# Dense accumulator banks lent to the slot ring: two-part dense sum, five-bank ring, later second gate block and re-timed placement

A Trainium2 kernel in raw Bass, reviewed for correctness before it was run.

## The reference

~~~python
import numpy as np
import jax
import jax.numpy as jnp
def _softmax(x, axis=-1):
    return jax.nn.softmax(x, axis=axis)
def _gelu(x):
    return jax.nn.gelu(x, approximate=True)
def _silu(x):
    return jax.nn.silu(x)
def _sigmoid(x):
    return jax.nn.sigmoid(x)
def _layernorm(x, axis=-1, eps=1e-05):
    m = jnp.mean(x, axis=axis, keepdims=True)
    v = jnp.var(x, axis=axis, keepdims=True)
    return (x - m) / jnp.sqrt(v + eps)
def _scatter_add(tgt, idx, src, axis=0):
    return tgt.at[idx].add(src)
def _segment_sum(src, seg, n):
    return jax.ops.segment_sum(src, seg, n)
kernel_name = 'mk_recurrent_d1_jaxref_r8_36ad3b'
def setup_inputs(seed: int=0):
    np.random.seed(seed)
    _w = jnp.asarray
    def _L0_attn_setup():
        import jax, jax.numpy as jnp
        import numpy as np
        ROPE_DIM = 64
        GN_GROUPS = 32
        GN_CHANNELS = 256
        GN_EPS = 1e-05
        def rope_rotate(x):
            T = x.shape[-2]
            inv_freq = 1.0 / 10000.0 ** (jnp.arange(0, ROPE_DIM, 2, dtype=jnp.float32) / ROPE_DIM)
            freqs = jnp.arange(T, dtype=jnp.float32)[:, None] * inv_freq[None, :]
            freqs = jnp.repeat(freqs, 2, axis=-1)
            cos, sin = (jnp.cos(freqs), jnp.sin(freqs))
            xr = x[..., :ROPE_DIM]
            x1, x2 = (xr[..., 0::2], xr[..., 1::2])
            rot = jnp.stack((-x2, x1), axis=-1).reshape(xr.shape)
            xr = xr * cos + rot * sin
            return jnp.concatenate([xr, x[..., ROPE_DIM:]], axis=-1)
        def group_norm_rows(x2d, weight, bias):
            N, Cc = x2d.shape
            xg = x2d.reshape(N, GN_GROUPS, Cc // GN_GROUPS)
            mu = xg.mean(-1, keepdims=True)
            var = xg.var(-1, keepdims=True)
            xn = ((xg - mu) * jax.lax.rsqrt(var + GN_EPS)).reshape(N, Cc)
            return xn * weight + bias
        def _reference_tuple_inner(X, S_n, W_Q, hh_b, gn_weight, gn_bias):
            B, T, _ = X.shape
            Q = jax.nn.relu(rope_rotate(X @ W_Q))
            H = jnp.tanh(Q + hh_b)
            C = H.shape[-1]
            out = group_norm_rows(H.reshape(-1, C), gn_weight, gn_bias).reshape(B, T, C)
            out = jnp.swapaxes(out, -2, -1).reshape(B, T, C)
            return (out, S_n)
        key = jax.random.key(seed)
        ks = jax.random.split(key, 4)
        B, T, I, C = (2, 512, 256, 256)
        X = jax.random.normal(ks[0], (B, T, I), dtype=jnp.float32)
        S_n = jnp.zeros((B, C), dtype=jnp.float32)
        W_Q = jax.random.normal(ks[1], (I, C), dtype=jnp.float32) / I
        hh_b = jax.random.normal(ks[2], (C,), dtype=jnp.float32) * 0.02
        gn_weight = jnp.ones((C,), dtype=jnp.float32)
        gn_bias = jnp.zeros((C,), dtype=jnp.float32)
        return {'X': X, 'S_n': S_n, 'W_Q': W_Q, 'hh_b': hh_b, 'gn_weight': gn_weight, 'gn_bias': gn_bias}
    _L0_attn_in = _L0_attn_setup()
    def _L0_ffn_setup():
        import jax, jax.numpy as jnp
        import numpy as np
        D = 256
        M = 128
        E = 32
        K = 6
        G = 8
        KG = 4
        SH = 256
        SCALE = 2.5
        def _route(xf, Wr, br):
            T = xf.shape[0]
            s = jax.nn.sigmoid(xf @ Wr.T + br)
            sg = s.reshape(T, G, E // G)
            group_w = jax.lax.top_k(sg, 2)[0].sum(-1)
            top_g = jax.lax.top_k(group_w, KG)[1]
            gmask = jnp.zeros((T, G), bool).at[jnp.arange(T)[:, None], top_g].set(True)
            masked = jnp.where(gmask[:, :, None], sg, 0.0).reshape(T, E)
            idx = jax.lax.top_k(masked, K)[1]
            w = jnp.take_along_axis(s, idx, axis=1)
            w = w / (w.sum(-1, keepdims=True) + 1e-20)
            return (idx, w * SCALE)
        key = jax.random.key(seed)
        ks = jax.random.split(key, 7)
        w = 0.02
        return {'hidden_tensor': jax.random.normal(ks[0], (2, 256, D), dtype=jnp.float32), 'Wr': jax.random.normal(ks[1], (E, D), dtype=jnp.float32) * w, 'br': jax.random.normal(ks[2], (E,), dtype=jnp.float32) * w, 'W1': jax.random.normal(ks[3], (E, M, D), dtype=jnp.float32) * w, 'W2': jax.random.normal(ks[4], (E, D, M), dtype=jnp.float32) * w, 'Ws1': jax.random.normal(ks[5], (SH, D), dtype=jnp.float32) * w, 'Ws2': jax.random.normal(ks[6], (D, SH), dtype=jnp.float32) * w}
    _L0_ffn_in = _L0_ffn_setup()
    _d = {'L0_attn_X': _L0_attn_in['X'], 'L0_attn_S_n': _L0_attn_in['S_n'], 'L0_attn_W_Q': _L0_attn_in['W_Q'], 'L0_attn_hh_b': _L0_attn_in['hh_b'], 'L0_attn_gn_weight': _L0_attn_in['gn_weight'], 'L0_attn_gn_bias': _L0_attn_in['gn_bias'], 'L0_ffn_Wr': _L0_ffn_in['Wr'], 'L0_ffn_br': _L0_ffn_in['br'], 'L0_ffn_W1': _L0_ffn_in['W1'], 'L0_ffn_W2': _L0_ffn_in['W2'], 'L0_ffn_Ws1': _L0_ffn_in['Ws1'], 'L0_ffn_Ws2': _L0_ffn_in['Ws2']}
    _x0 = _d['L0_attn_X']
    _d['L0_attn_X'] = jax.random.normal(jax.random.fold_in(jax.random.key(seed), 1), (2, 1024, 256), dtype=_x0.dtype)
    del _x0
    return _d
def reference(L0_attn_X, L0_attn_S_n, L0_attn_W_Q, L0_attn_hh_b, L0_attn_gn_weight, L0_attn_gn_bias, L0_ffn_Wr, L0_ffn_br, L0_ffn_W1, L0_ffn_W2, L0_ffn_Ws1, L0_ffn_Ws2):
    def _L0_attn_ref(X, S_n, W_Q, hh_b, gn_weight, gn_bias):
        import jax, jax.numpy as jnp
        import numpy as np
        ROPE_DIM = 64
        GN_GROUPS = 32
        GN_CHANNELS = 256
        GN_EPS = 1e-05
        def rope_rotate(x):
            T = x.shape[-2]
            inv_freq = 1.0 / 10000.0 ** (jnp.arange(0, ROPE_DIM, 2, dtype=jnp.float32) / ROPE_DIM)
            freqs = jnp.arange(T, dtype=jnp.float32)[:, None] * inv_freq[None, :]
            freqs = jnp.repeat(freqs, 2, axis=-1)
            cos, sin = (jnp.cos(freqs), jnp.sin(freqs))
            xr = x[..., :ROPE_DIM]
            x1, x2 = (xr[..., 0::2], xr[..., 1::2])
            rot = jnp.stack((-x2, x1), axis=-1).reshape(xr.shape)
            xr = xr * cos + rot * sin
            return jnp.concatenate([xr, x[..., ROPE_DIM:]], axis=-1)
        def group_norm_rows(x2d, weight, bias):
            N, Cc = x2d.shape
            xg = x2d.reshape(N, GN_GROUPS, Cc // GN_GROUPS)
            mu = xg.mean(-1, keepdims=True)
            var = xg.var(-1, keepdims=True)
            xn = ((xg - mu) * jax.lax.rsqrt(var + GN_EPS)).reshape(N, Cc)
            return xn * weight + bias
        def _reference_tuple_inner(X, S_n, W_Q, hh_b, gn_weight, gn_bias):
            B, T, _ = X.shape
            Q = jax.nn.relu(rope_rotate(X @ W_Q))
            H = jnp.tanh(Q + hh_b)
            C = H.shape[-1]
            out = group_norm_rows(H.reshape(-1, C), gn_weight, gn_bias).reshape(B, T, C)
            out = jnp.swapaxes(out, -2, -1).reshape(B, T, C)
            return (out, S_n)
        return _reference_tuple_inner(X, S_n, W_Q, hh_b, gn_weight, gn_bias)[0]
    def _L0_ffn_ref(hidden_tensor, Wr, br, W1, W2, Ws1, Ws2):
        import jax, jax.numpy as jnp
        import numpy as np
        D = 256
        M = 128
        E = 32
        K = 6
        G = 8
        KG = 4
        SH = 256
        SCALE = 2.5
        def _route(xf, Wr, br):
            T = xf.shape[0]
            s = jax.nn.sigmoid(xf @ Wr.T + br)
            sg = s.reshape(T, G, E // G)
            group_w = jax.lax.top_k(sg, 2)[0].sum(-1)
            top_g = jax.lax.top_k(group_w, KG)[1]
            gmask = jnp.zeros((T, G), bool).at[jnp.arange(T)[:, None], top_g].set(True)
            masked = jnp.where(gmask[:, :, None], sg, 0.0).reshape(T, E)
            idx = jax.lax.top_k(masked, K)[1]
            w = jnp.take_along_axis(s, idx, axis=1)
            w = w / (w.sum(-1, keepdims=True) + 1e-20)
            return (idx, w * SCALE)
        B, Tlen, C = hidden_tensor.shape
        xf = hidden_tensor.reshape(-1, C).astype(jnp.float32)
        T = xf.shape[0]
        idx, w = _route(xf, Wr, br)
        gate = jnp.zeros((T, E), w.dtype).at[jnp.arange(T)[:, None], idx].add(w)
        def step(acc, ew):
            w1, w2, g = ew
            h = jnp.square(jax.nn.relu(xf @ w1.T)) @ w2.T
            return (acc + g[:, None] * h, None)
        acc, _ = jax.lax.scan(step, jnp.zeros_like(xf), (W1, W2, gate.T))
        moe_out = acc.reshape(B, Tlen, C).astype(hidden_tensor.dtype)
        shared = jnp.square(jax.nn.relu(hidden_tensor @ Ws1.T)) @ Ws2.T
        return shared + moe_out
    x = L0_attn_X
    xn = _layernorm(x, axis=-1)
    s = _L0_attn_ref(xn, L0_attn_S_n, L0_attn_W_Q, L0_attn_hh_b, L0_attn_gn_weight, L0_attn_gn_bias)
    g = _silu(_L0_ffn_ref(xn, L0_ffn_Wr, L0_ffn_br, L0_ffn_W1, L0_ffn_W2, L0_ffn_Ws1, L0_ffn_Ws2))
    x = x + s * g
    return x
_drawn_inputs = setup_inputs
def setup_inputs(seed=0):
    import zlib
    import numpy as np
    out = dict(_drawn_inputs(seed))
    spreads = {'L0_attn_S_n': (0.0, 0.1), 'L0_attn_gn_weight': (1.0, 0.6), 'L0_attn_gn_bias': (0.0, 0.8)}
    factors = {'L0_attn_hh_b': 3.891,
     'L0_ffn_Wr': 4.16,
     'L0_ffn_br': 8.0,
     'L0_ffn_W1': 4.098,
     'L0_ffn_W2': 3.728,
     'L0_ffn_Ws1': 2.942,
     'L0_ffn_Ws2': 2.667}
    for name, (base, spread) in spreads.items():
        noise = np.random.default_rng([zlib.crc32(name.encode()), seed]).standard_normal(out[name].shape)
        drawn = base * np.exp(spread * noise) if base else spread * noise
        out[name] = jnp.asarray(drawn.astype(out[name].dtype))
    for name, factor in factors.items():
        out[name] = (out[name] * factor).astype(out[name].dtype)
    return out
~~~

## The kernel before

This version passed the check below.

Parts that the change does not touch are left out, as marked.

~~~python
import numpy as np
import concourse.bass as bass
from concourse import mybir
from contextlib import ExitStack
ALU = mybir.AluOpType
ACT = mybir.ActivationFunctionType
AX = mybir.AxisListType
PE_ONLY = [mybir.EngineType.PE]
F32 = mybir.dt.float32
F16 = mybir.dt.float16
I32 = mybir.dt.int32
P = 128
B, T, D = 2, 1024, 256
KC = D // P
E, M = 32, 128
SH = 256
NS = SH // M
N = NS + E
G, EG = 8, E // 8
KG, K = 4, 6
NT = B * T // P
J = 4
NCH = NT // J
CH = J * P
NG, GW = 32, 8
ROPE = 64
DENSE = (4, 1, 0, 0)
BLOCKS = [c for c in range(NCH) if DENSE[c]]
# ... lines 29 to 31 left out
ROUTED = [j for c in range(NCH) for j in routed_tiles(c)]
NR = len(ROUTED)
ROUTED_CHUNKS = [c for c in range(NCH) if len(routed_tiles(c))]
# ... lines 35 to 38 left out
PAIRS = NT // 2
TILES = (K * P * NR + E * (P - 1)) // P
GROUPS = (TILES + J - 1) // J
tiles_of = lambda g: range(g * J, min((g + 1) * J, TILES))
AT = TILES + TILES % 2
WSTEP = 2
WSTEPS = N // WSTEP
WRING = 9
POOL_STEPS = 11
SCALED = 1
W2STEP = 4
W2STEPS = -(-N // W2STEP)
XRING = 8
TRING = 8
HP = 2
HRING = 4
YRING = 6
KRING = 6
AHEAD = 5
OHRING = 4
GRING = 3
LEAD = 10
ADDS = (12, 5)
W_SCALE = 64.0
WQ_SCALE = 256.0
WR_SCALE = 64.0
LOW, HIGH = 0, 1
SCALE = 2.5
MARK = 4.0
NONE = -1.0
MAGIC = 0x5F3759DF
NEWTON = 3
HALF = 4
# ... lines 72 to 78 left out
def build(nc, x, w1, w2, wr, br, wq, hh_b, gn, cos, sin, consts, out, xtab, ytab, gtab):
    with ExitStack() as ctx:
        def sb(name, shape, dt=F32):
            return ctx.enter_context(nc.sbuf_tensor(name, shape, dt))
        def bank(name, shape, dt=F32):
            return ctx.enter_context(nc.psum_tensor(name, shape, dt))
        def sem(name):
            return ctx.enter_context(nc.semaphore(name))
# ... lines 87 to 177 left out
        xt = xgt[:, XRING * D:(XRING + TRING) * D].bitcast(F16).rearrange("p (a k h r) -> p a k h r", k=KC, h=2, r=P)
        hots = xgt[:, :].bitcast(F16)
        one_a = hots[:, 0:OHRING * K * AT].rearrange("p (s k r) -> p s k r", k=K, r=AT)
        one_b = hots[:, OHRING * K * P:2 * OHRING * K * P].rearrange("p (s k r) -> p s k r", k=K, r=P)
        wq_sb = xgt[:, OHRING * K * P:OHRING * K * P + KC * D].rearrange("p (k d) -> p k d", d=D)
        spare = xgt[:, OHRING * K * P + KC * D:OHRING * K * P + KC * D + AT]
        xb = xgt[:, :].rearrange("p (j d) -> p j d", d=D)
        hf = sb("hf", [P, HRING, CH])
        hp = bank("hp", [P, HP, CH])
        rot = bank("rot", [P, 3, 2, D])
        dp = bank("dp", [P, 2, 2, D])
        bp = bank("bp", [P, 2, D])
        flat = lambda b: rot[:, b].rearrange("p a d -> p (a d)")
        turned_x = lambda b: flat(b).bitcast(F16).rearrange("p (h k t r) -> p h k t r", h=2, k=KC, t=2)
        turned_words = lambda b: rot[:, b].rearrange("p t (k r) -> p t k r", r=P)
        halves = lambda b: flat(b).bitcast(F16).rearrange("p (c r h) -> p c h r", r=P, h=2)
        flat_q = bp[:, :, :].rearrange("p a d -> p (a d)")
        prefix = flat(2)
        x_landed = [sem(f"x_landed{c}") for c in range(NCH)]
        consts_landed = sem("consts_landed")
# ... lines 198 to 245 left out
        l1_done = sem("l1_done")
        relu_act = sem("relu_act")
        relu_dve = sem("relu_dve")
        squared = sem("squared")
        l2_done = sem("l2_done")
        shared_out = sem("shared_out")
        y_out = sem("y_out")
        y_act = sem("y_act")
        sum_done = sem("sum_done")
        sum_out = sem("sum_out")
        q_ready = sem("q_ready")
        hpre_ready = sem("hpre_ready")
        hh_ready = sem("hh_ready")
        hd_ready = sem("hd_ready")
        hsq_ready = sem("hsq_ready")
        hnorm_ready = sem("hnorm_ready")
        st_ready = sem("st_ready")
        sm_ready = sem("sm_ready")
        yk_used = sem("yk_used")
        tz_ready = sem("tz_ready")
        rows_ready = sem("rows_ready")
        UNITS, EARLY = units()
        NU = len(UNITS)
# ... lines 269 to 282 left out
                leaves[k] = pairs_of(routed_tiles(i))
        exits = [(k, h) for k in sorted(leaves) for h in range(len(leaves[k]))]
        exit_no = {kh: n for n, kh in enumerate(exits)}
        slot_exits = [kh for kh in exits if UNITS[kh[0]][0] == "slots"]
        store_no = {kh: v for v, kh in enumerate(slot_exits)}
        exit_by_act = lambda k, h: h == 1 and UNITS[k][1] % 2 == 1 and len(leaves[k]) > 1
        y_act_before = lambda v: sum(exit_by_act(*kh) for kh in slot_exits[:v])
        shared_no = {kh: v for v, kh in enumerate(kh for kh in exits if kh not in store_no)}
        sums = [(c, h) for c in BLOCKS for h in range(len(pairs_of(dense_tiles(c))))]
        last_of = {c: unit_at[("dense", c, experts_at(c)[-1])] for c in BLOCKS}
        COUNT_AT = EARLY - 3
        HOT_AT = EARLY
        PLACE_AT = HOT_AT + 1
        HOT_PAIRS = pairs_of(range(NR))
        PLACED = PLACE_AT + len(HOT_PAIRS)
        GATES_AT = [4, PLACED - 1][0:len(BLOCKS)]
        FIRST_SLOTS = EARLY + LEAD
        Q_AT = lambda p: FIRST_SLOTS - 1 + 3 * p
        ROT_AT = lambda p: Q_AT(p) + 1
        BIAS_AT = lambda p: Q_AT(p) + 2
        MEAN_AT = lambda p: Q_AT(p) + 3
        VAR_AT = lambda p: Q_AT(p) + 4
        ROOT_AT = lambda h: VAR_AT(HALF * h + HALF - 1) + 1
        NORM_AT = lambda p: ROOT_AT(p // HALF) + NEWTON + p % HALF
        TURN_AT = lambda p: BIAS_AT(PAIRS - 1) + 1 + 2 * p
        SM_AT = lambda p: TURN_AT(p) + 1
        WK_AT = lambda i: FIRST_SLOTS + 3 + i
        WEIGH_AT = lambda c: PLACED + 4 + c
# ... lines 311 to 313 left out
        LAST = unit_at[("slots", GROUPS - 1, 0)]
        ADD_AT = LAST + 4
# ... lines 316 to 322 left out
        FINISH = sorted(range(NT), key=sums_at)
# ... lines 324 to 327 left out
        END = after + 2
        assert adds_by(END - 1) == NR * K
        AGAIN = sorted(range(NCH), key=lambda c: min(finish_at[j] for j in tiles_in(c)))
# ... lines 331 to 334 left out
        by_act = lambda k: k < EARLY
        def wait_relu(engine, k):
            if by_act(k):
                engine.wait_ge(relu_act, k + 1)
            else:
                engine.wait_ge(relu_dve, k + 1 - EARLY)
        def wait_split(engine, s):
            if s < POOL_STEPS:
                engine.wait_ge(wlo_pool, s + 1)
            else:
                engine.wait_ge(wlo_dve, s - POOL_STEPS + 1)
        def wait_y(engine, v):
            if exit_by_act(*slot_exits[v]):
                engine.wait_ge(y_act, y_act_before(v + 1))
            else:
                engine.wait_ge(y_out, v + 1 - y_act_before(v + 1))
        left_at = lambda i: i + (1 if i == LAST else 2)
        leaving = lambda k: [i for i in (k - 2, k - 1) if i in leaves and UNITS[i][0] == "slots" and left_at(i) == k]
        uses = []
        for k in range(NU + 2):
            if k + 1 in leaves and UNITS[k + 1][0] == "slots" and len(leaves[k + 1]) > 1:
                uses.append(("turn", k + 1, 1))
            uses += [("leave", i, 0) for i in leaving(k) if i != LAST]
            if k + 2 in leaves and UNITS[k + 2][0] == "slots":
                uses.append(("turn", k + 2, 0))
            uses += [("leave", i, h) for i in leaving(k) for h in range(i != LAST, len(leaves[i]))]
        use_no = {use: n for n, use in enumerate(uses)}
        bank_of = {use: n % 3 for n, use in enumerate(uses)}
        def wait_bank(engine, *use):
            n = use_no[use]
            if n < 3:
                engine.wait_ge(shared_out, len(shared_no))
                engine.wait_ge(eoff_ready, 1)
                engine.wait_ge(gt_ready, len(BLOCKS))
            else:
                what, k, h = uses[n - 3]
                if what == "turn":
                    engine.wait_ge(xt_copied, leaves[k][h][-1] + 1)
                else:
                    wait_y(engine, store_no[k, h])
        @block.sync
        def _(sp):
            def load_x(c):
                sp.dma_start(xs[:, c * J:(c + 1) * J, :], x_chunk(x, c)).then_inc(x_landed[c], 16)
            def load_w1(s):
                if s >= WRING:
                    wait_split(sp, s - WRING)
                at = s * WSTEP * D
                sp.dma_start(wst[:, s % WRING, :, :].rearrange("p a w -> p (a w)"), w1[:, at:at + WSTEP * D])\
# ... lines 384 to 393 left out
            def store_gates(b):
                w = P * DENSE[BLOCKS[b]]
                sp.wait_ge(gt_ready, b + 1)
                sp.dma_start(gtab[b, :, 0:w], gt[:, 0:w]).then_inc(gt_stored, 16)
                sp.wait_ge(gt_stored, 16 * (b + 1))
            def load_gate(n):
                if n >= GRING:
# ... lines 401 to 452 left out
            W_LOADS = {EARLY: 15, EARLY + 1: 16}
# ... lines 454 to 477 left out
        def _(pool):
# ... lines 479 to 491 left out
            def low_w(s):
                pool.wait_ge(whi_ready, s + 1)
                nc.gpsimd.tensor_tensor(wlo[:, s * WSTEP:(s + 1) * WSTEP, :], wst[:, s % WRING, :, :],
                                        whi[:, s * WSTEP:(s + 1) * WSTEP, :], ALU.subtract).then_inc(wlo_pool, 1)
            def gate_root(b):
                c = BLOCKS[b]
                pool.wait_ge(gate_ready, b + 1)
# ... lines 499 to 519 left out
            scale_w(0)
            low_x(1)
            row_rstd(3)
            low_w(0)
            low_x(2)
            low_x(3)
            gate_root(0)
            for s in range(1, POOL_STEPS):
                low_w(s)
                if s == POOL_STEPS - 3:
                    for b in range(1, len(BLOCKS)):
                        gate_root(b)
            pool.wait_ge(ids_ready, 1)
            pool.wait_ge(xtab_stored, 16 * len(ROUTED_CHUNKS))
            for a in range(TILES):
                if a >= XRING:
                    pool.wait_ge(t_done, a - XRING + 1)
                nc.gpsimd.indirect_dma_start(xg[:, a % XRING, :], None, xtab,
                                             bass.IndirectOffsetOnAxis(ids[:, a:a + 1], 0))\
                  .then_inc(xg_landed[a % XRING], 16)
            for s in range(YRING):
                pool.wait_ge(y_stored[s], 16 * len(range(s, len(slot_exits), YRING)))
            pool.wait_ge(wlo_dve, WSTEPS - POOL_STEPS)
            for n in range(NR * K):
                if n >= AHEAD:
                    pool.wait_ge(yk_used, n - AHEAD + 1)
                nc.gpsimd.indirect_dma_start(yk[:, n % KRING, :], None, ytab,
                                             bass.IndirectOffsetOnAxis(slot[:, n // K, n % K:n % K + 1], 0))\
                  .then_inc(yk_landed[n % KRING], 16)
        @block.scalar
        def _(act):
            def normalise(j):
                act.wait_ge(rstd_ready, j // J + 1)
                if j >= J:
                    act.wait_ge(xlo_ready, j - J + 1)
                nc.scalar.activation(xn[:, j % J, :], xs[:, j, :], ACT.Identity, scale=rstd[:, j:j + 1],
                                     bias=shift[:, j:j + 1]).then_inc(xn_ready, 1)
            def high_x(j):
                act.wait_ge(xn_ready, j + 1)
                nc.scalar.activation(xn16[:, j, :, HIGH], xn[:, j % J, :], ACT.Copy).then_inc(xhi_ready, 1)
            def copy_x(i):
                act.wait_ge(xt_ready, i + 1)
                nc.scalar.activation(xh[:, :, :, 2 * i * P:(2 * i + 2) * P].rearrange("p h k r -> p (h k) r"),
                                     turned_x(i % 2).rearrange("p h k t r -> p (h k) (t r)"), ACT.Copy).then_inc(xh_ready, 1)
            def high_w(s):
                own = whi[:, s * WSTEP:(s + 1) * WSTEP, :]
                act.wait_ge(w_landed[s % WRING], 16 * (s // WRING + 1))
                if s < SCALED:
                    act.wait_ge(w_scaled, s + 1)
                    nc.scalar.activation(own, wst[:, s % WRING, :, :], ACT.Copy).then_inc(whi_ready, 1)
                elif s < POOL_STEPS:
                    nc.scalar.activation(wst[:, s % WRING, :, :], wst[:, s % WRING, :, :], ACT.Copy, scale=W_SCALE)
                    act.drain()
                    nc.scalar.activation(own, wst[:, s % WRING, :, :], ACT.Copy).then_inc(whi_ready, 1)
                else:
                    nc.scalar.activation(own, wst[:, s % WRING, :, :], ACT.Copy, scale=W_SCALE).then_inc(whi_ready, 1)
# ... lines 576 to 592 left out
            def square(k):
                wait_relu(act, k)
                nc.scalar.activation(hf[:, k % HRING, 0:width(k)], hf[:, k % HRING, 0:width(k)], ACT.Square,
                                     scale=1.0 / W_SCALE if UNITS[k][2] < NS and UNITS[k][0] != "slots" else 1.0).then_inc(squared, 1)
            def rows_hot(i):
                act.wait_ge(one_made, i + 1)
                nc.scalar.activation(one_a[:, i % OHRING], one_a[:, i % OHRING], ACT.Copy,
                                     scale=row_id[:, ROUTED[i]:ROUTED[i] + 1]).then_inc(one_ready, 1)
            def copy_slots(k, h):
                own = leaves[k][h]
                act.wait_ge(t_done, own[-1] + 1)
                if own[0] >= TRING:
                    act.wait_ge(l1_done, unit_at[("slots", (own[0] - TRING) // J, 0)] + 1)
                at = own[0] % TRING
                nc.scalar.activation(xt[:, at:at + len(own), :, :, :].rearrange("p a k h r -> p (a k) h r"),
                                     halves(bank_of["turn", k, h])[:, 0:len(own) * KC, :, :], ACT.Copy)\
                  .then_inc(xt_copied, len(own))
            def leave_shared(k):
                for h, own in enumerate(leaves[k]):
                    act.wait_ge(l2_done, exit_no[k, h] + 1)
                    nc.scalar.activation(acc[:, own[0]:own[-1] + 1, :], rot[:, h, 0:len(own), :], ACT.Copy)\
                      .then_inc(shared_out, 1)
            def leave_slots(k, h):
                own, v = leaves[k][h], store_no[k, h]
                act.wait_ge(l2_done, exit_no[k, h] + 1)
                if v >= YRING:
                    act.wait_ge(y_stored[v % YRING], 16 * (v // YRING))
                nc.scalar.activation(ysb[:, v % YRING, 0:len(own), :], rot[:, bank_of["leave", k, h], 0:len(own), :],
                                     ACT.Copy).then_inc(y_act, 1)
            def leave_sum(c):
                act.wait_ge(sum_done, BLOCKS.index(c) + 1)
                for h, own in enumerate(pairs_of(dense_tiles(c))):
                    nc.scalar.activation(acc[:, own[0]:own[-1] + 1, :], dp[:, h, 0:len(own), :], ACT.Copy)\
                      .then_inc(sum_out, 1)
            def silu_sum(j):
                f = FINISH.index(j)
                if j in ROUTED:
                    act.wait_ge(yk_used, K * (ROUTED.index(j) + 1))
                else:
                    act.wait_ge(sum_out, 1 + sums.index((j // J, j % J // 2)))
                if f >= 2:
                    act.wait_ge(rows_ready, f - 1)
                nc.scalar.activation(tz[:, f % 2, :], acc[:, j, :], ACT.Silu).then_inc(tz_ready, 1)
            def leave_shared_of(k):
                if k in leaves and UNITS[k][0] == "shared":
                    leave_shared(k)
            def split_x(tiles):
                for n, j in enumerate(tiles):
                    normalise(j)
                    if n:
                        high_x(j - 1)
                high_x(tiles[-1])
            act.wait_ge(consts_landed, 16 * 3)
            nc.scalar.activation(id16[:, :], ident, ACT.Copy)
            nc.scalar.activation(brhi[:, :], br_sb[:, :], ACT.Copy, scale=WR_SCALE)
            nc.scalar.activation(wrhi[:, :, :], wr_sb[:, :, :], ACT.Copy, scale=WR_SCALE).then_inc(consts_ready, 1)
            split_x(tiles_in(0))
            copy_x(0)
# ... lines 651 to 672 left out
            nc.scalar.activation(incl16[:, :], cst[0:E, 3 * P + NT:3 * P + NT + E], ACT.Copy)
            nc.scalar.activation(iota16[:, :], iota, ACT.Copy).then_inc(consts_ready, 1)
            high_w(1)
            HIGH_W = {3: (2, 3), 4: (4,), 5: (5, 6), 6: (7,), 8: (8,), 9: (9, 10), 10: (11,), 11: (12,), 12: (13,),
# ... lines 677 to 684 left out
            for k in range(EARLY, END):
# ... lines 686 to 695 left out
                    square(k)
                if k + 2 < NU and UNITS[k + 2][0] == "slots":
                    copy_slots(k + 2, 0)
                leave_shared_of(k - 2)
                for b in range(1, len(BLOCKS)):
                    if k == GATES_AT[b]:
                        copy_gates(b)
                for s in HIGH_W.get(k, ()):
                    high_w(s)
                if k == PLACE_AT:
                    act.wait_ge(branch_landed, 16 * 5)
                    nc.scalar.activation(wqhi[:, :, :], wq_sb, ACT.Copy, scale=WQ_SCALE).then_inc(wq_ready, 1)
                if k != LAST + 1:
                    for i in leaving(k):
                        if exit_by_act(i, 1):
                            leave_slots(i, 1)
                for p in pairs_at(k, BIAS_AT):
                    act.wait_ge(hpre_ready, p + 1)
                    nc.scalar.activation(hh, hpre, ACT.Tanh, scale=1.0 / WQ_SCALE).then_inc(hh_ready, 1)
                for p in pairs_at(k, MEAN_AT):
                    act.wait_ge(hd_ready, p + 1)
                    nc.scalar.activation(hh, hd_of(p), ACT.Square).then_inc(hsq_ready, 1)
                for p in pairs_at(k, SM_AT):
                    act.wait_ge(st_ready, p + 1)
                    for ch in range(KC):
                        op = nc.scalar.activation(turns_of(p // 2, ch)[:, :, 2 * (p % 2):2 * (p % 2) + 2],
                                                  bp[:, ch, :].rearrange("p (jj r) -> p r jj", jj=2), ACT.Identity,
                                                  scale=gn_sb[:, ch:ch + 1], bias=gn_sb[:, 2 + ch:3 + ch])
                    op.then_inc(sm_ready, 1)
                for c in BLOCKS:
                    if k == last_of[c] + 3:
                        leave_sum(c)
                for j in finishing(k):
                    silu_sum(j)
        @block.tensor
        def _(pe):
            def transpose_x(i):
                if i >= 2:
                    pe.wait_ge(xh_ready, i - 1)
                for t in range(2):
                    j = 2 * i + t
                    pe.wait_ge(xlo_ready, j + 1)
                    for half in range(2):
                        for kc in range(KC):
                            mm = nc.tensor.transpose(turned_x(i % 2)[:, half, kc, t, :],
                                                     xn16[:, j, kc * P:(kc + 1) * P, (HIGH, LOW)[half]], id16[:, :])
                mm.then_inc(xt_ready, 1)
            def router(c):
                pe.wait_ge(xh_ready, 2 * c + 2)
                if c > 0:
                    pe.wait_ge(th_ready, c)
                for q in range(J):
# ... lines 748 to 751 left out
                    for kc in range(KC):
                        nc.tensor.matmul(o, xh[:, 0, kc, cols], wrlo[:, kc, :], start=False, stop=False)
                        nc.tensor.matmul(o, xh[:, 1, kc, cols], wrhi[:, kc, :], start=False, stop=False)
                        mm = nc.tensor.matmul(o, xh[:, 0, kc, cols], wrhi[:, kc, :], start=False, stop=(kc == KC - 1))
                mm.then_inc(logits_ready, 1)
            def turn_gates(b):
                pe.wait_ge(groot_ready, b + 1)
                if b == 0:
                    pe.wait_ge(th_ready, NCH)
                else:
                    pe.wait_ge(shared_out, len(shared_no))
                for q in range(DENSE[BLOCKS[b]]):
                    mm = nc.tensor.transpose((flat_q, flat(0))[b][0:E, q * P:(q + 1) * P], root[:, q, :], ident)
                mm.then_inc(gt_turned, 1)
            def count_before(c):
                n0, n1 = first_routed(c), first_routed(c + 1)
                pe.wait_ge(selm_ready, ROUTED_CHUNKS.index(c) + 1)
                nc.tensor.matmul(prefix[:, n0 * E:n1 * E], tri16[:, :], selm[:, n0:n1, :].rearrange("p j e -> p (j e)"),
                                 start=True, stop=False, skip_group_check=True)
                for i in range(n1 - 1):
                    first = max(i + 1, n0)
                    mm = nc.tensor.matmul(prefix[:, first * E:n1 * E], ones16[:, :],
                                          selm[:, i, :].unsqueeze(1).broadcast_to([P, n1 - first, E]),
                                          start=False, stop=(i == n1 - 2), skip_group_check=True)
                mm.then_inc(prefix_ready, 1)
            def count():
                pe.wait_ge(gt_ready, 1)
                for i in range(NR):
                    mm = nc.tensor.matmul(flat_q[0:E, 0:1], selm[:, i, :], ones16[:, 0:1], start=(i == 0), stop=(i == NR - 1))
                mm.then_inc(count_ready, 1)
            def bases():
                pe.wait_ge(nt_ready, 1)
                nc.tensor.matmul(flat_q[:, P:P + E], ntf[:, :], tri16[0:E, 0:E], start=True, stop=True, skip_group_check=True)
                nc.tensor.matmul(flat_q[0:E, 2 * P:2 * P + 1], incl16[:, :], ntf[:, 0:1], start=True, stop=True,
                                 skip_group_check=True).then_inc(base_ready, 1)
            def experts():
                pe.wait_ge(step_ready, 1)
                nc.tensor.matmul(flat_q[0:1, 3 * P:4 * P], ones16[0:E, 0:1], step_sb[:, :], start=True, stop=True,
                                 skip_group_check=True).then_inc(eid_ready, 1)
            def place(tiles):
                for i in tiles:
                    pe.wait_ge(one_ready, i + 1)
# ... lines 794 to 810 left out
            def first(k):
# ... lines 812 to 833 left out
                else:
# ... lines 835 to 838 left out
                    for n in range(experts_in(i, u) if kind == "dense" else 1):
                        o = hp[:, k % HP, n * w:(n + 1) * w]
                        for kc in range(KC):
# ... lines 842 to 844 left out
                            mm = nc.tensor.matmul(o, lo, xh[:, 0, kc, cols], start=False, stop=(kc == KC - 1))
                mm.then_inc(l1_done, 1)
            def second_slots(k, h):
                own = leaves[k][h]
                pe.wait_ge(squared, k + 1)
                wait_bank(pe, "leave", k, h)
                for q, a in enumerate(own):
                    s = a - tiles_of(UNITS[k][1])[0]
                    mm = nc.tensor.matmul(rot[:, bank_of["leave", k, h], q, :], hf[:, k % HRING, s * P:(s + 1) * P],
                                          w2_all[:, bass.ds(at[k][s], D)], start=True, stop=True, skip_group_check=True)
                mm.then_inc(l2_done, 1)
            def second_shared(k):
                pe.wait_ge(squared, k + 1)
                for h, own in enumerate(leaves[k]):
                    before = [v for (i, b), v in shared_no.items() if b == h and v < shared_no[k, h]]
                    if before:
                        pe.wait_ge(shared_out, before[-1] + 1)
                    for q in range(len(own)):
                        hcols = slice((2 * h + q) * P, (2 * h + q + 1) * P)
                        for u in range(NS):
                            mm = nc.tensor.matmul(rot[:, h, q, :], hf[:, (k - 1 + u) % HRING, hcols], w2s[:, u, :],
                                                  start=(u == 0), stop=(u == NS - 1), skip_group_check=True)
                    mm.then_inc(l2_done, 1)
            def second_dense(k):
                kind, c, u = UNITS[k]
                pe.wait_ge(squared, k + 1)
                if u == 0 and c != BLOCKS[0]:
                    pe.wait_ge(sum_out, sum(1 for i, h in sums if i < c))
                for n in range(experts_in(c, u)):
                    e = u + n
                    pe.wait_ge(w2_landed[e // W2STEP], 16)
                    for q in range(DENSE[c]):
                        cols = slice((n * DENSE[c] + q) * P, (n * DENSE[c] + q + 1) * P)
                        mm = nc.tensor.matmul(dp[:, q // 2, q % 2, :], hf[:, k % HRING, cols], w2s[:, e, :],
                                              start=(e == 0 and q % 2 == 0), stop=(e == N - 1), skip_group_check=True)
                if k == last_of[c]:
                    mm.then_inc(sum_done, 1)
            def queries(p):
                if p == 0:
                    pe.wait_ge(wqlo_ready, 1)
                else:
                    pe.wait_ge(hpre_ready, p)
                for half in range(2):
                    cols = slice((2 * p + half) * P, (2 * p + half + 1) * P)
                    for kc in range(KC):
# ... lines 890 to 893 left out
                        mm = nc.tensor.matmul(bp[:, half, :], lo, wqhi[:, kc, :], start=False, stop=(kc == KC - 1),
                                              skip_group_check=True)
                mm.then_inc(q_ready, 1)
            def turn_branch(p):
                pe.wait_ge(hnorm_ready, p + 1)
# ... lines 899 to 902 left out
                for ch in range(KC):
                    for half in range(2):
                        mm = nc.tensor.transpose(bp[:, ch, half * P:(half + 1) * P], hd_of(p)[:, half, ch * P:(ch + 1) * P], ident)
                mm.then_inc(st_ready, 1)
            pe.wait_ge(consts_ready, 1)
            pe.wait_ge(split_ready, 1)
# ... lines 909 to 916 left out
            for k in range(2, NU + 2):
                if k == 3:
                    turn_chunk(NCH - 1)
                for b in range(len(BLOCKS)):
                    if k == GATES_AT[b]:
                        turn_gates(b)
                if k == 4:
                    pe.wait_ge(consts_ready, 2)
                    count_before(1)
                if k == COUNT_AT:
                    count_before(2)
                if 0 <= k - PLACE_AT < len(HOT_PAIRS):
                    place(HOT_PAIRS[k - PLACE_AT])
                if k + 1 < NU and UNITS[k + 1][0] == "slots" and len(leaves[k + 1]) > 1:
                    turn_slots(k + 1, 1)
                if 2 <= k < NU and k != LAST + 1:
                    first(k)
                if k == COUNT_AT:
                    count_before(3)
                    count()
                    bases()
                kind = UNITS[k - 2][0]
                if kind == "dense":
                    second_dense(k - 2)
                if kind == "shared" and k - 2 in leaves:
                    second_shared(k - 2)
                if k == COUNT_AT:
                    experts()
                for i in leaving(k):
                    if i != LAST:
                        second_slots(i, 0)
# ... lines 948 to 959 left out
        def _(dve):
# ... lines 961 to 1111 left out
                op.then_inc(relu_dve, 1)
            def leave_slots(k, h):
                own, v = leaves[k][h], store_no[k, h]
                dve.wait_ge(l2_done, exit_no[k, h] + 1)
                if v >= YRING:
                    dve.wait_ge(y_stored[v % YRING], 16 * (v // YRING))
                elif v == 0:
                    dve.wait_ge(wlo_pool, POOL_STEPS)
                nc.vector.tensor_copy(ysb[:, v % YRING, 0:len(own), :], rot[:, bank_of["leave", k, h], 0:len(own), :]).then_inc(y_out, 1)
            def add(n):
                j = ROUTED[n // K]
                dve.wait_ge(yk_landed[n % KRING], 16 * (n // KRING + 1))
                if n == 0:
                    dve.wait_ge(shared_out, len(shared_no))
                nc.vector.scalar_tensor_tensor(acc[:, j, :], yk[:, n % KRING, :], wk[:, n // K, n % K:n % K + 1],
                                               acc[:, j, :], ALU.mult, ALU.add).then_inc(yk_used, 1)
                dve.drain()
            def finish(j):
                f = FINISH.index(j)
# ... lines 1131 to 1134 left out
                dve.wait_ge(x_again[j // J], 16)
                nc.vector.tensor_tensor(xb[:, j, :], acc[:, j, :], xb[:, j, :], ALU.add).then_inc(rows_ready, 1)
            def one_hot(i):
                if i >= OHRING:
# ... lines 1139 to 1192 left out
            dve.wait_ge(eid_ready, 1)
            nc.vector.tensor_scalar(eoff[:, :], flat_q[0:1, 3 * P:4 * P], float(E - 1), float(D), ALU.min, ALU.mult)
            dve.drain()
            nc.vector.tensor_scalar(eoff[:, :], eoff[:, :], float(NS * D), None, ALU.add).then_inc(eoff_ready, 1)
            dve.wait_ge(consts_ready, 2)
            for i in range(NR):
                one_hot(i)
                if i % 2 == 1 or i == NR - 1:
                    relu(HOT_AT + i // 2)
                if i == 1:
                    weigh(1)
            dve.wait_ge(one_used, NR)
            nc.vector.tensor_scalar(spare, flat_q[:, 0:AT], 0.0, row_id[:, ROUTED[-1]:ROUTED[-1] + 1],
                                    ALU.is_equal, ALU.mult)
            dve.drain()
            nc.vector.scalar_tensor_tensor(ids[:, :], flat_q[:, 0:AT], -1.0, spare, ALU.add, ALU.add)\
              .then_inc(ids_ready, 1)
            dve.wait_ge(wq_ready, 1)
            nc.vector.tensor_scalar(hbs[:, :], hbs[:, :], WQ_SCALE, None, ALU.mult)
            nc.vector.scalar_tensor_tensor(wqlo[:, :, :], wq_sb, WQ_SCALE, wqhi[:, :, :], ALU.mult, ALU.subtract)\
              .then_inc(wqlo_ready, 1)
            for k in range(HOT_AT + len(HOT_PAIRS), END):
                if k < NU and k != LAST + 1:
                    relu(k)
                for i in leaving(k):
                    for h in range(len(leaves[i])):
                        if not exit_by_act(i, h):
                            leave_slots(i, h)
                if k == LAST + 1:
                    relu(k)
                for s in range(POOL_STEPS, WSTEPS):
                    if k == PLACED - 1 + (s - POOL_STEPS) // 2:
                        low_w(s)
                for c in range(2, NCH):
                    if k == WEIGH_AT(c):
                        weigh(c)
                for i in range(0, NR, 2):
                    if k == WK_AT(i):
                        slot_gates(i)
                for p in pairs_at(k, ROT_AT):
                    rotate(p)
                for p in pairs_at(k, BIAS_AT):
                    add_bias(p)
                for p in pairs_at(k, MEAN_AT):
                    group_mean(p)
                for h in range(PAIRS // HALF):
                    if k == ROOT_AT(h):
                        group_root(0)
                    if 0 <= k - ROOT_AT(h) < NEWTON:
                        group_root(k - ROOT_AT(h) + 1)
                for p in pairs_at(k, VAR_AT):
                    group_var(p)
                for p in pairs_at(k, NORM_AT):
                    group_norm(p)
                for n in range(adds_by(k - 1), adds_by(k)):
                    add(n)
                for j in finishing(k - 1):
                    finish(j)
def kernel(L0_attn_X, L0_attn_S_n, L0_attn_W_Q, L0_attn_hh_b, L0_attn_gn_weight, L0_attn_gn_bias,
           L0_ffn_Wr, L0_ffn_br, L0_ffn_W1, L0_ffn_W2, L0_ffn_Ws1, L0_ffn_Ws2):
    import concourse.bacc as bacc
    from concourse.bass_utils import run_bass_kernel_spmd
    arr = lambda a: np.asarray(a)
    flat = np.ascontiguousarray
# ... lines 1257 to 1263 left out
    sign = np.tile(np.array([-1.0, 1.0]), ROPE // 2)
    rows = np.arange(P)
    tile_first = np.array([P * ROUTED.index(j) if j in ROUTED else 0 for j in range(NT)])
    consts = np.concatenate([
        np.eye(P), rows[:, None] < rows[None, :], np.tile(rows, (P, 1)), rows[:, None] + tile_first[None, :] + 1,
# ... lines 1269 to 1285 left out
    args = [nc.dram_tensor(f"in_{k}", a.shape, F32, kind="ExternalInput").ap() for k, a in arrays.items()]
    out = nc.dram_tensor("out", (NT, P, D), F32, kind="ExternalOutput").ap()
    xtab = nc.dram_tensor("xtab", (NR * P, D), F32, kind="Internal").ap()
    ytab = nc.dram_tensor("ytab", (TILES * P, D), F32, kind="Internal").ap()
    gtab = nc.dram_tensor("gtab", (len(BLOCKS), E, CH), F32, kind="Internal").ap()
# ... lines 1291 to 1294 left out
~~~

## The change

During the slot phase the two PSUM banks of the dense accumulator held an unfinished sum that nothing touched. The change closes block 0's sum after the lead experts, parks it in `acc`, and lets slot transposes and second-layer outputs rotate over five banks instead of three. After the last slot group the remaining experts start a fresh sum in the same banks, and the vector engine adds it to the parked part. The lead is shortened by one unit, placement starts one unit earlier, and the gates of the second dense block move behind the slots, off the critical path.

~~~diff
--- before.py
+++ after.py
@@ -56,9 +56,9 @@
 KRING = 6
 AHEAD = 5
 OHRING = 4
 GRING = 3
-LEAD = 10
+LEAD = 9
 ADDS = (12, 5)
 W_SCALE = 64.0
 WQ_SCALE = 256.0
 WR_SCALE = 64.0
@@ -183,10 +183,10 @@
         spare = xgt[:, OHRING * K * P + KC * D:OHRING * K * P + KC * D + AT]
         xb = xgt[:, :].rearrange("p (j d) -> p j d", d=D)
         hf = sb("hf", [P, HRING, CH])
         hp = bank("hp", [P, HP, CH])
-        rot = bank("rot", [P, 3, 2, D])
-        dp = bank("dp", [P, 2, 2, D])
+        rot = bank("rot", [P, 5, 2, D])
+        dp = rot[:, 3:5]
         bp = bank("bp", [P, 2, D])
         flat = lambda b: rot[:, b].rearrange("p a d -> p (a d)")
         turned_x = lambda b: flat(b).bitcast(F16).rearrange("p (h k t r) -> p h k t r", h=2, k=KC, t=2)
         turned_words = lambda b: rot[:, b].rearrange("p t (k r) -> p t k r", r=P)
@@ -251,8 +251,10 @@
         shared_out = sem("shared_out")
         y_out = sem("y_out")
         y_act = sem("y_act")
         sum_done = sem("sum_done")
+        lead_done = sem("lead_done")
+        lead_out = sem("lead_out")
         sum_out = sem("sum_out")
         q_ready = sem("q_ready")
         hpre_ready = sem("hpre_ready")
         hh_ready = sem("hh_ready")
@@ -288,15 +290,16 @@
         exit_by_act = lambda k, h: h == 1 and UNITS[k][1] % 2 == 1 and len(leaves[k]) > 1
         y_act_before = lambda v: sum(exit_by_act(*kh) for kh in slot_exits[:v])
         shared_no = {kh: v for v, kh in enumerate(kh for kh in exits if kh not in store_no)}
         sums = [(c, h) for c in BLOCKS for h in range(len(pairs_of(dense_tiles(c))))]
+        lead_last, lead_end = EARLY + LEAD - 1, NS + LEAD
         last_of = {c: unit_at[("dense", c, experts_at(c)[-1])] for c in BLOCKS}
         COUNT_AT = EARLY - 3
         HOT_AT = EARLY
-        PLACE_AT = HOT_AT + 1
+        PLACE_AT = HOT_AT
         HOT_PAIRS = pairs_of(range(NR))
         PLACED = PLACE_AT + len(HOT_PAIRS)
-        GATES_AT = [4, PLACED - 1][0:len(BLOCKS)]
+        GATES_AT = [4, EARLY + LEAD + GROUPS + 2][0:len(BLOCKS)]
         FIRST_SLOTS = EARLY + LEAD
         Q_AT = lambda p: FIRST_SLOTS - 1 + 3 * p
         ROT_AT = lambda p: Q_AT(p) + 1
         BIAS_AT = lambda p: Q_AT(p) + 2
@@ -357,22 +360,28 @@
             uses += [("leave", i, 0) for i in leaving(k) if i != LAST]
             if k + 2 in leaves and UNITS[k + 2][0] == "slots":
                 uses.append(("turn", k + 2, 0))
             uses += [("leave", i, h) for i in leaving(k) for h in range(i != LAST, len(leaves[i]))]
-        use_no = {use: n for n, use in enumerate(uses)}
-        bank_of = {use: n % 3 for n, use in enumerate(uses)}
+        JOIN = uses.index(("turn", EARLY + LEAD + 3, 0)) + 1
+        bank_of, user_before, last_user = {}, {}, {}
+        for n, use in enumerate(uses):
+            b = n % 3 if n < JOIN else (3, 4, *[(JOIN + i) % 3 for i in range(3)])[(n - JOIN) % 5]
+            bank_of[use], user_before[use], last_user[b] = b, last_user.get(b), use
+        def wait_left(engine, use):
+            what, k, h = use
+            if what == "turn":
+                engine.wait_ge(xt_copied, leaves[k][h][-1] + 1)
+            else:
+                wait_y(engine, store_no[k, h])
         def wait_bank(engine, *use):
-            n = use_no[use]
-            if n < 3:
+            if user_before[use]:
+                wait_left(engine, user_before[use])
+            elif bank_of[use] >= 3:
+                engine.wait_ge(lead_out, 2)
+            else:
                 engine.wait_ge(shared_out, len(shared_no))
                 engine.wait_ge(eoff_ready, 1)
-                engine.wait_ge(gt_ready, len(BLOCKS))
-            else:
-                what, k, h = uses[n - 3]
-                if what == "turn":
-                    engine.wait_ge(xt_copied, leaves[k][h][-1] + 1)
-                else:
-                    wait_y(engine, store_no[k, h])
+                engine.wait_ge(gt_ready, 1)
         @block.sync
         def _(sp):
             def load_x(c):
                 sp.dma_start(xs[:, c * J:(c + 1) * J, :], x_chunk(x, c)).then_inc(x_landed[c], 16)
@@ -525,19 +534,18 @@
             low_x(3)
             gate_root(0)
             for s in range(1, POOL_STEPS):
                 low_w(s)
-                if s == POOL_STEPS - 3:
-                    for b in range(1, len(BLOCKS)):
-                        gate_root(b)
             pool.wait_ge(ids_ready, 1)
             pool.wait_ge(xtab_stored, 16 * len(ROUTED_CHUNKS))
             for a in range(TILES):
                 if a >= XRING:
                     pool.wait_ge(t_done, a - XRING + 1)
                 nc.gpsimd.indirect_dma_start(xg[:, a % XRING, :], None, xtab,
                                              bass.IndirectOffsetOnAxis(ids[:, a:a + 1], 0))\
                   .then_inc(xg_landed[a % XRING], 16)
+            for b in range(1, len(BLOCKS)):
+                gate_root(b)
             for s in range(YRING):
                 pool.wait_ge(y_stored[s], 16 * len(range(s, len(slot_exits), YRING)))
             pool.wait_ge(wlo_dve, WSTEPS - POOL_STEPS)
             for n in range(NR * K):
@@ -618,8 +626,13 @@
                 if v >= YRING:
                     act.wait_ge(y_stored[v % YRING], 16 * (v // YRING))
                 nc.scalar.activation(ysb[:, v % YRING, 0:len(own), :], rot[:, bank_of["leave", k, h], 0:len(own), :],
                                      ACT.Copy).then_inc(y_act, 1)
+            def leave_lead():
+                act.wait_ge(lead_done, 1)
+                for h, own in enumerate(pairs_of(dense_tiles(BLOCKS[0]))):
+                    nc.scalar.activation(acc[:, own[0]:own[-1] + 1, :], dp[:, h, 0:len(own), :], ACT.Copy)\
+                      .then_inc(lead_out, 1)
             def leave_sum(c):
                 act.wait_ge(sum_done, BLOCKS.index(c) + 1)
                 for h, own in enumerate(pairs_of(dense_tiles(c))):
                     nc.scalar.activation(acc[:, own[0]:own[-1] + 1, :], dp[:, h, 0:len(own), :], ACT.Copy)\
@@ -631,8 +644,10 @@
                 else:
                     act.wait_ge(sum_out, 1 + sums.index((j // J, j % J // 2)))
                 if f >= 2:
                     act.wait_ge(rows_ready, f - 1)
+                elif f == 0:
+                    act.wait_ge(gt_stored, 16 * len(BLOCKS))
                 nc.scalar.activation(tz[:, f % 2, :], acc[:, j, :], ACT.Silu).then_inc(tz_ready, 1)
             def leave_shared_of(k):
                 if k in leaves and UNITS[k][0] == "shared":
                     leave_shared(k)
@@ -701,9 +716,9 @@
                     if k == GATES_AT[b]:
                         copy_gates(b)
                 for s in HIGH_W.get(k, ()):
                     high_w(s)
-                if k == PLACE_AT:
+                if k == PLACE_AT + 1:
                     act.wait_ge(branch_landed, 16 * 5)
                     nc.scalar.activation(wqhi[:, :, :], wq_sb, ACT.Copy, scale=WQ_SCALE).then_inc(wq_ready, 1)
                 if k != LAST + 1:
                     for i in leaving(k):
@@ -721,9 +736,11 @@
                         op = nc.scalar.activation(turns_of(p // 2, ch)[:, :, 2 * (p % 2):2 * (p % 2) + 2],
                                                   bp[:, ch, :].rearrange("p (jj r) -> p r jj", jj=2), ACT.Identity,
                                                   scale=gn_sb[:, ch:ch + 1], bias=gn_sb[:, 2 + ch:3 + ch])
                     op.then_inc(sm_ready, 1)
-                for c in BLOCKS:
+                if k == lead_last + 2:
+                    leave_lead()
+                for c in BLOCKS[1:]:
                     if k == last_of[c] + 3:
                         leave_sum(c)
                 for j in finishing(k):
                     silu_sum(j)
@@ -758,9 +775,9 @@
                 pe.wait_ge(groot_ready, b + 1)
                 if b == 0:
                     pe.wait_ge(th_ready, NCH)
                 else:
-                    pe.wait_ge(shared_out, len(shared_no))
+                    wait_left(pe, last_user[0])
                 for q in range(DENSE[BLOCKS[b]]):
                     mm = nc.tensor.transpose((flat_q, flat(0))[b][0:E, q * P:(q + 1) * P], root[:, q, :], ident)
                 mm.then_inc(gt_turned, 1)
             def count_before(c):
@@ -869,15 +886,22 @@
                 kind, c, u = UNITS[k]
                 pe.wait_ge(squared, k + 1)
                 if u == 0 and c != BLOCKS[0]:
                     pe.wait_ge(sum_out, sum(1 for i, h in sums if i < c))
+                if u == lead_end and c == BLOCKS[0]:
+                    for b in (3, 4):
+                        wait_left(pe, last_user[b])
+                ends = (lead_end - 1, N - 1) if c == BLOCKS[0] else (N - 1,)
+                starts = (0, lead_end) if c == BLOCKS[0] else (0,)
                 for n in range(experts_in(c, u)):
                     e = u + n
                     pe.wait_ge(w2_landed[e // W2STEP], 16)
                     for q in range(DENSE[c]):
                         cols = slice((n * DENSE[c] + q) * P, (n * DENSE[c] + q + 1) * P)
                         mm = nc.tensor.matmul(dp[:, q // 2, q % 2, :], hf[:, k % HRING, cols], w2s[:, e, :],
-                                              start=(e == 0 and q % 2 == 0), stop=(e == N - 1), skip_group_check=True)
+                                              start=(e in starts and q % 2 == 0), stop=(e in ends), skip_group_check=True)
+                if k == lead_last:
+                    mm.then_inc(lead_done, 1)
                 if k == last_of[c]:
                     mm.then_inc(sum_done, 1)
             def queries(p):
                 if p == 0:
@@ -924,18 +948,18 @@
                     pe.wait_ge(consts_ready, 2)
                     count_before(1)
                 if k == COUNT_AT:
                     count_before(2)
-                if 0 <= k - PLACE_AT < len(HOT_PAIRS):
-                    place(HOT_PAIRS[k - PLACE_AT])
                 if k + 1 < NU and UNITS[k + 1][0] == "slots" and len(leaves[k + 1]) > 1:
                     turn_slots(k + 1, 1)
                 if 2 <= k < NU and k != LAST + 1:
                     first(k)
                 if k == COUNT_AT:
                     count_before(3)
                     count()
                     bases()
+                if 0 <= k - PLACE_AT < len(HOT_PAIRS):
+                    place(HOT_PAIRS[k - PLACE_AT])
                 kind = UNITS[k - 2][0]
                 if kind == "dense":
                     second_dense(k - 2)
                 if kind == "shared" and k - 2 in leaves:
@@ -1117,8 +1141,15 @@
                     dve.wait_ge(y_stored[v % YRING], 16 * (v // YRING))
                 elif v == 0:
                     dve.wait_ge(wlo_pool, POOL_STEPS)
                 nc.vector.tensor_copy(ysb[:, v % YRING, 0:len(own), :], rot[:, bank_of["leave", k, h], 0:len(own), :]).then_inc(y_out, 1)
+            def leave_sum(c):
+                dve.wait_ge(sum_done, BLOCKS.index(c) + 1)
+                if c == BLOCKS[0]:
+                    dve.wait_ge(lead_out, 2)
+                for h, own in enumerate(pairs_of(dense_tiles(c))):
+                    o = acc[:, own[0]:own[-1] + 1, :]
+                    nc.vector.tensor_tensor(o, dp[:, h, 0:len(own), :], o, ALU.add).then_inc(sum_out, 1)
             def add(n):
                 j = ROUTED[n // K]
                 dve.wait_ge(yk_landed[n % KRING], 16 * (n // KRING + 1))
                 if n == 0:
@@ -1198,10 +1229,8 @@
             for i in range(NR):
                 one_hot(i)
                 if i % 2 == 1 or i == NR - 1:
                     relu(HOT_AT + i // 2)
-                if i == 1:
-                    weigh(1)
             dve.wait_ge(one_used, NR)
             nc.vector.tensor_scalar(spare, flat_q[:, 0:AT], 0.0, row_id[:, ROUTED[-1]:ROUTED[-1] + 1],
                                     ALU.is_equal, ALU.mult)
             dve.drain()
@@ -1220,11 +1249,11 @@
                             leave_slots(i, h)
                 if k == LAST + 1:
                     relu(k)
                 for s in range(POOL_STEPS, WSTEPS):
-                    if k == PLACED - 1 + (s - POOL_STEPS) // 2:
+                    if k == PLACED + (s - POOL_STEPS) // 2:
                         low_w(s)
-                for c in range(2, NCH):
+                for c in range(1, NCH):
                     if k == WEIGH_AT(c):
                         weigh(c)
                 for i in range(0, NR, 2):
                     if k == WK_AT(i):
@@ -1243,8 +1272,10 @@
                 for p in pairs_at(k, VAR_AT):
                     group_var(p)
                 for p in pairs_at(k, NORM_AT):
                     group_norm(p)
+                if k == last_of[BLOCKS[0]] + 3:
+                    leave_sum(BLOCKS[0])
                 for n in range(adds_by(k - 1), adds_by(k)):
                     add(n)
                 for j in finishing(k - 1):
                     finish(j)
~~~

## The check

The check is the build for the chip, then a run in the instruction-level simulator with its race detector on. The run must end, and the outputs must be finite and agree with the reference within bounds. The ways it can end:

A. it passes
B. a data race: two accesses to the same memory (SBUF, PSUM or DRAM) that nothing orders, a PSUM bank conflict among them
C. a semaphore race: a wait that different increments can meet, or an increment or clear that is not ordered with a wait and can change what the wait sees
D. deadlock or hang: instructions wait on each other for ever, whether the build finds the cycle, the simulator stops, or the run times out
E. NaN or inf turns up in an output or on the way
F. wrong values: finite, but they differ from the reference by more than the check allows
G. a read of memory that was never written or still holds another tile's data, or an access out of bounds
H. the build refuses the kernel: no space, an operand or instruction that the hardware rules do not allow, or a check of the builder such as low-precision accumulation
I. the chip stops the program with an error

## The review, before the run

Numbers used: EARLY = 8 (inferred from the visible indices), LEAD = 9, TILES = 97, GROUPS = 25. Lead units are 8..16 (experts 2..10). Slots are 17..41, so LAST = 41. The rest of block 0 is 42..64 and block 1 starts at 65.

**PSUM space.** hp 2 + rot 5 + bp 1 = 8 banks, as before. `dp = rot[:, 3:5]` keeps shape [P, 2, 2, D], and each output stays inside one bank.

**Handing banks 3 and 4 over.**
- `lead_done` fires from unit 16, which PE handles at k=18.
- ACT's `leave_lead` runs at k=18 and raises `lead_out` to 2.
- JOIN = 7, because turn(20,0) is use 6. Use 7, turn(20,1), takes bank 3 at PE k=19, and use 8, leave(17,0), takes bank 4.
- Both have no earlier user, so both take the `lead_out` 2 branch.
- ACT's k=18 work needs only PE and DVE work of k≤18, so there is no cycle.

**Five-bank ring.** Banks run 0,1,2,0,1,2,0 and then 3,4,1,2,0 repeating.
- Uses 9, 10 and 11 follow uses 4, 5 and 6 on banks 1, 2 and 0, and `user_before` records exactly those.
- The tuple assignment reads `last_user.get(b)` before overwriting it.
- In steady state a use waits for one five places back, always from an earlier iteration. The tail at k=40..42 also holds.
- `xt_copied` grows in tile order, and `wait_y` counts are unchanged.

**Taking the banks back.** Expert 11 is unit 42, which PE handles at k=44. It waits for `last_user[3]` and `last_user[4]`. `start` is set at q=0 and q=2, once per bank. By the Trainium skill's PSUM page that clears the whole bank's written bits, so q=1 and q=3 overwrite stale slot data. The lead sum is e=0..10 and the second e=11..33, so no expert is lost or counted twice.

**Joining the parts.** DVE `leave_sum` at k=67 waits for `sum_done` 1 and `lead_out` 2, then adds one PSUM operand to one SBUF operand. `sum_out` gets two DVE increments, then one from ACT for block 1. The third cannot come early, because PE's block-1 start waits for 2. PE runs `first(67)` before `second_dense(65)`, so DVE's preceding `relu(67)` is reachable.

**hf ring.** `first(k)` still follows the second layer of k-4 in PE order.

**Placement.** `place` for pair 0 is now at PE k=8, after `first(8)`. DVE does one_hot 0 and 1, then relu(8). one_hot(4) needs place(0), which is available. `rows_hot` must sit before `square`, since the visible part after it has none. The `eoff` read of bp is drained before one_hot(0). PLACED = 14 leaves `low_w` at k=14..16, and `wqhi` stays at k=9.

**Gates of block 1.**
- weigh(1) runs at DVE k=19. weigh(2) and weigh(3) run at 20 and 21, and slot_gates(0) at 20, so the inputs exist.
- Pool runs gate_root(1) after issuing the gathers, which needs t_done 89, and before the `y_stored` waits.
- PE turns the gates at k=44 into bank 0 after `last_user[0]` has left.
- ACT copies at k=44. The first `silu_sum` is no earlier than ADD_AT = 45, so its `gt_stored` wait of 32 does not precede the copy.
- Relaxing the first-bank wait to `gt_ready` 1 is right, because the second turn now comes after all slot uses.

**acc.** Tiles 0..3 are now live from k=18 rather than k=67. Nothing visible overlays them. Routed tiles are disjoint.

**Least trust.** The unseen part of the second gate path deserves it. SP's `store_gates(1)` must follow GATES_AT, or y stores would stall behind it and deadlock. `gate`, `root` and `gt` must also not be overwritten by anything else while they hold block 1's gates. slot_gates of chunk 2 after weigh(3) shows that weights are kept per tile. The second-block handling visible on ACT and PE is written against GATES_AT. The new `gt_stored` wait suggests overlays were considered.

Numerics: one extra fp32 add.

Chances: A 68, B 10, C 2, D 9, E 1, F 4, G 3, H 3, I 0.
Forecast: A.

## The result

The version passed the check. It also gave the right result on a Trainium2 chip.

## Which parts matter

Each of these was run through the same check:

- the change without its part at lines 879 to 938 (from `start=(e == 0 and q % 2 == 0), stop=(e == N - 1), skip_group_check=Tru`) of the kernel before: deadlocked ("DeadlockException: Deadlock detected! / simulate(): machine quiescent with 8 timeline(s) still parked — deadlock: /   core 0 I-129: parked on SemWait { wait: SyncWait { sync_type: semaphore, id: 200, ant_name: Some("y_out"), wait_mode: sem_ge_imm, wait_value: Some(1), wait_reg: None }, receive_overhead_ns: 0 }")

## Why

F stands for `EARLY + LEAD`, the first slot unit. With EARLY = 8, which is inferred because `units()` is left out, F is 17, LAST is 41, the dense tail of block 0 is units 42 to 64, and block 1 starts at 65.

**Handing banks 3 and 4 to the slots.** PE closes the lead sum with `ends`, which holds `lead_end - 1`, and raises `lead_done` when `k == lead_last`. ACT's `leave_lead` waits for that, copies both halves of `dp` into `acc`, and raises `lead_out` to 2. The first ring uses of banks 3 and 4 have no earlier user, so `wait_bank` takes `engine.wait_ge(lead_out, 2)`.

Counted out, `("turn", 20, 0)` is use 6 and JOIN is 7. Uses 7 and 8, `("turn", 20, 1)` and `("leave", 17, 0)`, therefore take banks 3 and 4, both at PE trip 19. `leave_lead` sits at ACT trip 18. A wait for 1 would let PE write bank 4 while ACT may still read it (not run).

**The run with a part left out.** The part from line 879 to 938 holds the new `start`/`stop` flags, the `lead_done` increment and the move of `place` behind `first(k)`. Without it the kernel deadlocked.

The code gives this account. ACT parks in `leave_lead` at trip 18, because nothing raises `lead_done`. In PE's trip 19, `turn_slots(k + 1, 1)` stands before `second_slots(i, 0)`. PE parks at the turn on `lead_out`, so it reaches neither `first(19)` nor the second-layer matmuls of unit 17. DVE's trip 19 begins with `relu(19)`, which needs `first(19)`, and `leave_slots(17, 0)` behind it needs the `l2_done` of those matmuls, so `y_out` stays 0.

A waiter for `y_out` at 1 fits the printed message, since `wait_y` for output 0 asks for exactly that. The message names neither the engine nor the first waiter. The run also undid the move of `place`, so it does not by itself single out the missing increment.

**Taking the banks back.** At `u == lead_end` PE waits through `wait_left(pe, last_user[b])` for b = 3 and 4. Then `starts` sets `start` at `lead_end` for q = 0 and q = 2, once per bank. The Trainium skill's PSUM page says this clears the written bits of the whole bank for the quadrants written, so q = 1 and q = 3 overwrite. Without `lead_end` in `starts`, the second sum would add onto leftover slot data wherever the last slot matmuls left the written bits set (not run).

**Joining the two sums.** The lead covers e = 0 to 10 and the tail e = 11 to 33, so each expert counts once. DVE's `leave_sum` waits for `sum_done` and `lead_out` 2, then adds `dp` to `acc`. DVE raises `sum_out` twice and ACT once. ACT's increment cannot come early, because PE's block 1 waits for `sum_out` 2 before its first matmul into `dp`, and ACT needs the second `sum_done`.

**Ring order.** `user_before` records the real last user of each bank, so it stays right where the period changes from 3 to 5. Uses 9, 10 and 11 follow uses 4, 5 and 6 on banks 1, 2 and 0. The old rule `uses[n - 3]` would name the wrong holder there (not run).

**Second gate block.** `turn_gates(1)` now stands at PE trip 44, behind all slot trips, and waits for `last_user[0]`. `wait_bank` accordingly asks for `gt_ready` 1 instead of `len(BLOCKS)`. Had it kept `len(BLOCKS)`, PE would have waited at its first slot turn, trip 15, for gates that PE itself turns at trip 44 (not run).

**Not settled.** `units()`, `turn_slots`, `copy_gates`, ACT lines 686 to 695 and SP's loop are left out. What shares memory with `gt`, and where `store_gates(1)` sits, cannot be read. That these agree rests on the pass and on the right result on the chip.

## On a chip

The Trainium skill's PSUM page says two engines on one bank and quadrant at the same time raise an error and can give wrong data, so the bank hand-overs between PE, ACT and DVE have to be ordered. The check counts a PSUM bank conflict as a data race, and the version passed it. The version also gave the right result on a Trainium2 chip. Nothing shown gives a time on the chip or how often the run was repeated.

## The review in hindsight

The forecast was right. The deciding step was to count the ring uses around JOIN, "JOIN = 7, because turn(20,0) is use 6", and to set the trip of `leave_lead` against the first users of banks 3 and 4: "ACT's k=18 work needs only PE and DVE work of k≤18, so there is no cycle." The run with a part left out stops in a deadlock that fits this hand-over, so the attention went to the right place.

The return of the banks was also closed by lines: the two `last_user` waits, and `start` at q = 0 and q = 2. So was the mixed increment of `sum_out`, through PE's wait for 2 before block 1.

For the `gt_ready` relaxation the review says why the weaker wait suffices. It could have gone one step further: the old wait would have made PE wait for its own later trip, so the relaxation was required. The remaining doubt, SP's `store_gates(1)` and overlays of `gt`, concerns lines left out and was named as such.

## What to carry to other kernels

When an accumulator's banks are lent out in the middle of a sum, check five things: the end of the first part, its copy out, the wait of the first borrower, the owner's wait until the last borrower's data has been read out, and a fresh `start` per bank when the banks come back. The producer's increment, the copy and the borrower's wait belong together: the run without a part that holds the increment deadlocked. When a ring changes its period, look up each bank's real last user instead of a fixed distance. When work moves later on an engine, check every earlier wait of that engine for counts which only that work can raise.
